# A change to a kernel

A Trainium2 kernel in raw Bass. Each change is traced through the code before it is run; then its result is given, and at the end why.

## The inputs

From the reference program:

~~~python
kernel_name = 'mk_vit_tower_d4_tok_img1024_r4_225faa'
~~~

The reference program's inputs, by name, type and shape:

~~~text
x: float32 [32, 3, 96, 96]
L0_tok_weight: float32 [256, 768]
L0_tok_class_token: float32 [1, 1, 256]
L0_tok_pos_embedding: float32 [1, 1, 256]
L0_attn_Wq: float32 [256, 256]
L0_attn_Wk: float32 [256, 256]
L0_attn_Wv: float32 [256, 256]
L0_attn_u: float32 [16, 16]
L0_attn_v: float32 [16, 16]
L0_attn_Wo: float32 [256, 256]
L0_attn_bo: float32 [256]
L0_ffn_w1: float32 [1024, 256]
L0_ffn_conv_w: float32 [1024, 1, 3]
L0_ffn_conv_b: float32 [1024]
L0_ffn_w2: float32 [256, 1024]
L1_attn_W1: float32 [256, 256]
L1_attn_b1: float32 [256]
L1_attn_W2: float32 [16, 256]
L1_attn_b2: float32 [16]
L1_attn_W3: float32 [16, 256]
L1_attn_b3: float32 [16]
L1_attn_A: float32 [256, 16]
L1_ffn_W1: float32 [4, 256, 1024]
L1_ffn_b1: float32 [4, 1024]
L1_ffn_W2: float32 [4, 1024, 256]
L1_ffn_b2: float32 [4, 256]
L1_ffn_Wu: float32 [256, 1]
L1_ffn_bu: float32 [1]
L2_attn_W_in: float32 [256, 1024]
L2_attn_conv_w: float32 [4, 1, 512]
L2_attn_conv_b: float32 [512]
L2_attn_W_x: float32 [512, 96]
L2_attn_W_dt: float32 [64, 512]
L2_attn_b_dt: float32 [512]
L2_attn_A_log: float32 [512, 16]
L2_attn_D: float32 [512]
L2_attn_W_out: float32 [512, 256]
L2_ffn_router_w: float32 [256, 16]
L2_ffn_gate_w: float32 [16, 256, 256]
L2_ffn_up_w: float32 [16, 256, 256]
L2_ffn_down_w: float32 [16, 256, 256]
L3_attn_w_ln1: float32 [256]
L3_attn_w_ln2: float32 [256]
L3_attn_W_qkvz: float32 [256, 3072]
L3_attn_W_ba: float32 [256, 16]
L3_attn_conv_w: float32 [2048, 4]
L3_attn_dt_bias: float32 [8]
L3_attn_A_log: float32 [8]
L3_attn_gate_norm_w: float32 [128]
L3_attn_W_out: float32 [1024, 256]
L3_attn_W_router: float32 [256, 8]
L3_attn_W_gate_e: float32 [8, 256, 128]
L3_attn_W_up_e: float32 [8, 256, 128]
L3_attn_W_down_e: float32 [8, 128, 256]
L3_ffn_w_ln1: float32 [256]
L3_ffn_Wq: float32 [256, 1024]
L3_ffn_Wkva: float32 [256, 64]
L3_ffn_Wkvb: float32 [32, 512]
L3_ffn_Wo: float32 [1024, 256]
L3_ffn_w_ln2: float32 [256]
L3_ffn_Wgate: float32 [256, 8]
L3_ffn_expert_bias: float32 [8]
L3_ffn_Wg: float32 [8, 256, 128]
L3_ffn_Wu: float32 [8, 256, 128]
L3_ffn_Wd: float32 [8, 128, 256]
L3_ffn_sWg: float32 [1, 256, 128]
L3_ffn_sWu: float32 [1, 256, 128]
L3_ffn_sWd: float32 [1, 128, 256]
~~~

## The kernel

This version passes the check below. Parts that the changes do not touch are left out, as marked.

~~~python
import math
from contextlib import ExitStack
import concourse.bass as bass
import numpy as np
from concourse import mybir
ALU = mybir.AluOpType
ACT = mybir.ActivationFunctionType
F32 = mybir.dt.float32
F32R = mybir.dt.float32r
BF16 = mybir.dt.bfloat16
U32 = mybir.dt.uint32
X = mybir.AxisListType.X
P = 128
B, S, D = 32, 37, 256
G = 3
TT = G * S
NT = 11
T = NT * TT
KC = D // P
NCH = 3
CH = T // NCH
BANK = 512
ROWS = [(0, 96), (96, TT)]
ROUND = 12582912.0
def sems(nc, stack, names):
    made = {n: nc.alloc_semaphore(n) for n in names.split()}
    for sem in made.values():
        nc.gpsimd.nop().then_inc(sem, 1)
    nc.all_engine_barrier()
    stack.callback(lambda: nc.clear_and_free_semaphores(list(made.values())))
    return made
def bufs(nc, stack):
    def sb(name, shape, dt=F32):
        return stack.enter_context(nc.sbuf_tensor(name, shape, dt))
    def ps(name, shape, dt=F32):
        return stack.enter_context(nc.psum_tensor(name, shape, dt))
    return sb, ps
def chain(eng, sem, at=0):
    n = [0]
    def link(ins):
        n[0] += 1
        ins.then_inc(sem, 1)
        eng.wait_ge(sem, at + n[0] + 1)
    link.count = lambda: n[0]
    return link
def flat2(ap):
    return ap.rearrange("p a d -> p (a d)")
def span(i, n):
    return slice(i * n, (i + 1) * n) if isinstance(i, int) else bass.ds(i * n if n > 1 else i, n)
def norm_transpose(nc, name, h, xT, ident, eps, center, w_dram=None, w_plus=0.0, x_tok=None, turn=True,
                   loads=()):
    with ExitStack() as stack:
        sb, ps = bufs(nc, stack)
# ... lines 54 to 61 left out
        half = sb(f"{name}_half", [TT, NT])
# ... lines 63 to 69 left out
        block = stack.enter_context(nc.Block())
        @block.sync
        def _(sp):
            if w_dram is not None:
                sp.dma_start(w[:, :], w_dram).then_inc(s["w_loaded"], 16)
            for dst, src in loads:
                sp.dma_start(dst, src).then_inc(s["loaded"], 16)
            if loads:
                sp.wait_ge(s["loaded"], 16 * len(loads) + 1)
# ... lines 79 to 120 left out
        def _(pool):
            for n, (a, b) in enumerate(halves):
                pool.wait_ge(s["var_ready"], n + 2)
                nc.gpsimd.tensor_tensor(rstd[:, a:b], var[:, a:b], half[:, a:b], ALU.pow).then_inc(s["rstd_ready"], 1)
# ... lines 125 to 161 left out
        sb, ps = bufs(nc, stack)
# ... lines 163 to 169 left out
        ones = sb("tok_ones", [P, P])
# ... lines 171 to 175 left out
        add = sb("tok_addend", [TT, NT, D])
        pos = sb("tok_pos", [TT, D])
        ss = sb("tok_ssb", [TT, NT])
        ms = sb("tok_msb", [TT, NT])
        mx = sb("tok_mx", [TT, NT])
        half = sb("tok_halfb", [TT, NT])
# ... lines 182 to 190 left out
        block = stack.enter_context(nc.Block())
# ... lines 192 to 205 left out
            def squares(g):
                act.wait_ge(s[f"tok_x{g}"], 33)
                for t in range(*parts[g]):
                    if t >= 2:
                        act.wait_ge(s["tok_ss"], t)
                    nc.scalar.activation(junk[:, t % 2, :], x[:, t, :], ACT.Square, accum_out=ss[:, t:t + 1]
                                         ).then_inc(s["tok_ss"], 1)
# ... lines 213 to 329 left out
        sb, ps = bufs(nc, stack)
# ... lines 331 to 360 left out
        pT = sb("a_pTb", [TT, PG, TT])
# ... lines 362 to 367 left out
        block = stack.enter_context(nc.Block())
# ... lines 369 to 432 left out
            def project(i):
                pe.wait_ge(s["a_oT"], i + 2)
                for g in range(PG):
                    m = min(G, H - G * g) * 16
                    last = nc.tensor.matmul(psT[0:TT, 1, 0:D], oT[0:m, g, :], wo[0:m, g, :],
                                            start=(g == 0), stop=(g == PG - 1))
                last.then_inc(s["a_out_mm"], 1)
# ... lines 440 to 622 left out
    SP = S + 2
    with ExitStack() as stack:
        sb, ps = bufs(nc, stack)
# ... lines 626 to 628 left out
        cw = sb("f_cw", [P, FC, 3])
# ... lines 630 to 637 left out
        ones = sb("f_ones_b", [P, P])
# ... lines 639 to 650 left out
        acc = [sb(f"f_acc{u}", [P, B + 1, S]) for u in range(2)]
# ... lines 652 to 661 left out
        block = stack.enter_context(nc.Block())
# ... lines 663 to 676 left out
            def first_tap(c, u):
                act.wait_ge(s["f_hp"], 3 * c + 4)
                act.wait_ge(s["f_silu"], c)
                nc.scalar.activation(acc[u][:, :, :], hp[u][:, :, 0:S], ACT.Identity, scale=flat2(cw[:, span(c, 1), 0:1]),
                                     bias=cb[:, span(c, 1)]).then_inc(s["f_conv1"], 1)
            def silu(c, u):
                act.wait_ge(s["f_conv3"], c + 2)
                nc.scalar.activation(flat2(act1[:, span(c, 1), :]), acc[u][:, :, :].rearrange("p b j -> p (b j)"),
                                     ACT.Silu).then_inc(s["f_silu"], 1)
# ... lines 686 to 867 left out
        _, ps = bufs(nc, stack)
# ... lines 869 to 873 left out
        pp = ps(f"{name}_pp", [P, NBK, BANK])
        block = stack.enter_context(nc.Block())
# ... lines 876 to 887 left out
        def _(dve):
            for m, (a, b) in enumerate(parts):
                dve.wait_ge(s_mm, m + 2)
                nc.vector.tensor_tensor(dst[:, a:b, :],
                                        pp[0:TT, m % NBK, 0:(b - a) * n].rearrange("p (t n) -> p t n", n=n),
                                        bias[:, :].unsqueeze(1).broadcast_to([TT, b - a, n]), ALU.add
                                        ).then_inc(s_done, 1)
def stage_gate1(nc, d, h, xT, ident):
    N = 16
    W = D + 2 * N
    with ExitStack() as stack:
        sb, ps = bufs(nc, stack)
# ... lines 900 to 910 left out
        block = stack.enter_context(nc.Block())
        @block.scalar
        def _(act):
            nc.scalar.activation(e[:, :, :], pre[:, :, 0:D], ACT.Abs).then_inc(s["g_abs"], 1)
            act.wait_ge(s["g_abs"], 2)
            nc.scalar.activation(e[:, :, :], e[:, :, :], ACT.Exp, scale=-1.0).then_inc(s["g_exp"], 1)
            act.wait_ge(s["g_exp"], 2)
            nc.scalar.activation(ln[:, :, :], e[:, :, :], ACT.Ln, bias=1.0).then_inc(s["g_ln"], 1)
# ... lines 919 to 936 left out
        block = stack.enter_context(nc.Block())
        @block.scalar
        def _(act):
            for k in range(KC):
                nc.scalar.activation(xh[:, k, :], xT[:, k, :], ACT.Copy).then_inc(s[f"{name}_high"], 1)
        @block.vector
        def _(dve):
            for k in range(KC):
                dve.wait_ge(s[f"{name}_high"], k + 2)
                nc.vector.tensor_tensor(xl[:, k, :], xT[:, k, :], xh[:, k, :].bitcast(F32), ALU.subtract
                                        ).then_inc(s[f"{name}_low"], 1)
# ... lines 948 to 950 left out
def experts(nc, name, w_dram, w0, gates, xh, xl, h, E, U, FC, gated, up_bias=None):
# ... lines 952 to 956 left out
    WC = BW + (D if biases else 0)
    UP = 3 * FC
# ... lines 959 to 961 left out
    with ExitStack() as stack:
        sb, ps = bufs(nc, stack)
# ... lines 964 to 969 left out
        wh = [sb(f"{name}_whb{u}", [P, WC], F32R) for u in range(U)]
        wl = [sb(f"{name}_wlb{u}", [P, WC], F32R) for u in range(U)]
        HW = (LAG + 1) * 4 * TT if LAG == 1 else T
        hh = sb(f"{name}_hh", [P, FC, HW], F32R)
        hl = sb(f"{name}_hl", [P, FC, HW], F32R)
# ... lines 975 to 981 left out
        block = stack.enter_context(nc.Block())
# ... lines 983 to 1013 left out
        def _(pool):
            with pool.Fori(0, E // U) as i:
                for u in range(U):
                    r, q = raw(i, u)
                    pool.wait_ge(s[f"wh{r}"], q + 2)
                    nc.gpsimd.tensor_tensor(wl[u][:, :], w[r][:, :], wh[u][:, :].bitcast(F32), ALU.subtract
                                            ).then_inc(s[f"split{r}"], 1)
        @block.tensor
        def _(pe):
            def up(i, u, g):
                lo, hi = GROUPS[g]
                N = (hi - lo) * TT
# ... lines 1026 to 1083 left out
        def _(act):
# ... lines 1085 to 1089 left out
            def main(i, u, n):
                g, f = divmod(n, FC)
                lo, hi = GROUPS[g]
                N = (hi - lo) * TT
# ... lines 1094 to 1129 left out
        def _(dve):
# ... lines 1131 to 1148 left out
            def unit(i, u, g, before):
                lo, hi = GROUPS[g]
                N = (hi - lo) * TT
# ... lines 1152 to 1180 left out
def stage_ffn1(nc, d, h, xT, ident):
    E = 4
    with ExitStack() as stack:
        sb, ps = bufs(nc, stack)
# ... lines 1185 to 1200 left out
            def _(act):
                nc.scalar.activation(u[:, :, :], z[:, :, :], ACT.Sigmoid).then_inc(s["e_u"], 1)
# ... lines 1203 to 1218 left out
        xh, xl = (sb(f"e_x{n}", [P, KC, T + 1], F32R) for n in "hl")
# ... lines 1220 to 1236 left out
def stage_scan(nc, d, h, xT, ident):
    DI, R, N, K = 512, 64, 16, 4
    C = DI // P
    SP = S + K - 1
    NB = (B + 1) // NCH
    W = C * CH
    with ExitStack() as stack:
        sb, ps = bufs(nc, stack)
# ... lines 1245 to 1272 left out
            def _(sp):
                sp.wait_ge(s["s_dbl"], NCH + 1)
                for t in range(NCH):
                    for m in range(2):
                        sp.dma_start(bc_dram[t, :, m, :], xdbl[R + m * N:R + (m + 1) * N, t * CH:(t + 1) * CH]
                                     ).then_inc(s["s_bc_out"], 16)
                sp.wait_ge(s["s_bc_out"], 6 * 16 + 1)
# ... lines 1280 to 1307 left out
                def first_tap(c):
                    act.wait_ge(s["s_x"], 3 * c + 4)
                    if c >= 2:
                        act.wait_ge(s["s_xc_done"], c)
                    nc.scalar.activation(acc[c % 2][:, :, :], xp[c % 2][:, :, 0:S], ACT.Identity, scale=cw[:, c, 0:1],
                                         bias=cb[:, c:c + 1]).then_inc(s["s_tap0"], 1)
# ... lines 1314 to 1338 left out
            def _(pool):
                for n in range(2):
                    nc.gpsimd.memset(xp[n][:, :, :], 0.0).then_inc(s["s_edge"], 1)
                for t in range(NCH):
                    pool.wait_ge(s["s_u"], t + 2)
                    lf, ef = (flat2(x[:, t, :, :]) for x in (ln, e))
                    nc.gpsimd.tensor_tensor(lf, lf, ef, ALU.subtract).then_inc(s["s_log"], 1)
# ... lines 1346 to 1398 left out
        with ExitStack() as inner:
            sb2, ps2 = bufs(nc, inner)
            HC, YB, DB = 2, 6, 4
            HW = HC * CH
# ... lines 1403 to 1424 left out
            def slot(t, n):
                bank, half = divmod(n - done[t], 2)
                return po[0:TT, bank, half * D:(half + 1) * D]
            def wide(ap):
# ... lines 1429 to 1450 left out
            def _(act):
                act.wait_ge(s["c_zero"], 2)
                for k, (u, n) in enumerate(at):
# ... lines 1454 to 1456 left out
                    for c in range(HC):
                        last = nc.scalar.activation(da[k % 2][:, c * CH:(c + 1) * CH], delta[:, t, c0 + c, :], ACT.Exp,
                                                    scale=a[:, n, c0 + c:c0 + c + 1])
# ... lines 1460 to 1464 left out
            def _(pool):
# ... lines 1466 to 1475 left out
                def outputs(k):
                    n = at[k][1]
                    pool.wait_ge(s["c_vec"], k + 2)
                    one = wide(st[k % YB][:, :])
# ... lines 1480 to 1489 left out
            def _(pe):
                def project(t, n):
# ... lines 1492 to 1579 left out
def top2_gates(nc, name, logits, gates, iota, ident, E, capacity=None):
    with ExitStack() as stack:
        sb, ps = bufs(nc, stack)
# ... lines 1583 to 1592 left out
        one = sb(f"{name}_one", [2 * E, T])
        pt = ps(f"{name}_pt", [P, NCH, BANK])
        pb = ps(f"{name}_pb", [P, BANK])
        block = stack.enter_context(nc.Block())
        @block.scalar
        def _(act):
            act.wait_ge(s["max"], 2)
            nc.scalar.activation(p[:, :, :], p[:, :, :], ACT.Exp).then_inc(s["exp"], 1)
# ... lines 1601 to 1615 left out
        def _(dve):
            link = chain(dve, s["v"])
            wide = [TT, NT, E]
# ... lines 1619 to 1664 left out
def stage_moe2(nc, d, h, xT, ident):
    E = 16
    capacity = max(1, math.ceil(B * S * 2 / E * 1.25))
    with ExitStack() as stack:
        sb, _ = bufs(nc, stack)
# ... lines 1670 to 1676 left out
        xh, xl = (sb(f"m_x{n}", [P, KC, T + 1], F32R) for n in "hl")
# ... lines 1678 to 1684 left out
def stage_delta(nc, d, h, xT, ident):
    HK, HV, DK, K = 4, 8, 128, 4
    CV = 2 * HK + HV
    NB = (B + 1) // NCH
    SP = S + K - 1
    W2 = HK * TT
    with ExitStack() as stack:
        sb, ps = bufs(nc, stack)
        layer, loads = linear(sb, "dp", d["d_w_ba"], 2 * HV, d["d_b_ba"])
        norm_transpose(nc, "dn", h, xT, ident, 1e-6, False, w_dram=d["d_ln1"], w_plus=1.0, loads=loads)
        ba = sb("d_ba", [TT, NT, 2 * HV])
        projected(nc, "dp", xT, layer, ba)
        mix = sb("d_mix", [P, CV, T])
        beta = sb("d_beta", [TT, NT, HV])
        g = sb("d_g", [TT, NT, HV])
        pT = sb("d_pT", [TT, NT, HV, TT])
# ... lines 1701 to 1744 stand in the diff
                act.wait_ge(s["dc_e"], 2)
                nc.scalar.activation(e[:, :, :], e[:, :, :], ACT.Exp, scale=-1.0).then_inc(s["dc_e"], 1)
                act.wait_ge(s["dc_e"], 3)
# ... lines 1748 to 1783 stand in the diff
                link(nc.vector.tensor_scalar(uu[:, :, :], e[:, :, :], 1.0, None, ALU.add))
                link(nc.vector.scalar_tensor_tensor(uu[:, :, :], uu[:, :, :], -1.0, e[:, :, :], ALU.add, ALU.subtract))
                link(nc.vector.tensor_tensor(ln[:, :, :], ln[:, :, :], uu[:, :, :], ALU.subtract))
                link(nc.vector.scalar_tensor_tensor(ln[:, :, :], ba[:, :, HV:], 0.0, ln[:, :, :], ALU.max, ALU.add))
# ... lines 1788 to 1874 stand in the diff
            pd = [ps2(f"da_pd{u}", [P, 2, BANK]) for u in range(2)]
            pk = [ps2(f"da_pk{u}", [P, 2, BANK]) for u in range(2)]
            block = inner.enter_context(nc.Block())
            wide = [TT, HV, TT]
            @block.sync
            def _(sp):
                sp.dma_start(m[:, :, :], d["d_masks"]).then_inc(s["da_in"], 16)
                sp.wait_ge(s["da_bt"], NCH + 1)
                sp.dma_start(b_dram.rearrange("b h i -> h b i"), bT[:, :].rearrange("h (b i) -> h b i", i=S)
                             ).then_inc(s["da_b_out"], 16)
                for i in range(NT):
                    sp.wait_ge(s["da_kept"], i + 2)
                    for q in range(G):
                        at = slice(q * S, (q + 1) * S)
                        for lo, hi in ((0, 32), (32, S)):
                            sp.dma_start(a_dram[i * G + q, :, lo:hi, :].rearrange("h j i -> j h i"),
                                         am[q * S + lo:q * S + hi, i, :, at]).then_inc(s["da_out"], 16)
                sp.wait_ge(s["da_b_out"], 17)
                sp.wait_ge(s["da_out"], NT * G * 2 * 16 + 1)
            @block.gpsimd
            def _(pool):
                pool.wait_ge(s["da_in"], 17)
                for i in range(NT):
                    if i >= 2:
# ... lines 1899 to 1904 stand in the diff
                for n in range(NCH):
# ... lines 1906 to 1912 stand in the diff
                    if i == 1:
                        pe.wait_ge(s["da_bt"], NCH + 1)
                    if i >= 2:
                        pe.wait_ge(s["da_p"], i)
                    for n in (1, 0):
                        for c in range(HK):
# ... lines 1919 to 1930 left out
            def _(act):
# ... lines 1932 to 1936 left out
                for i in range(NT):
                    act.wait_ge(s["da_dec_mm"], i + 2)
                    if i >= 2:
                        act.wait_ge(s["da_p"], i)
                    nc.scalar.activation(ex[i % 2][:, :, :].rearrange("p (o h) x -> p o (h x)", o=2),
                                         pd[i % 2][0:TT, :, 0:W2], ACT.Exp).then_inc(s["da_exp"], 1)
            @block.vector
            def _(dve):
                dve.wait_ge(s["da_in"], 17)
# ... lines 1946 to 1953 stand in the diff
                    dve.wait_ge(s["da_kk_mm"], i + 2)
                    one = ex[i % 2][:, :, :].rearrange("p (c r) x -> p c r x", r=2)
                    kk = [pk[i % 2][0:TT, n, 0:W2].rearrange("p (c x) -> p c x", x=TT).unsqueeze(2).broadcast_to(rep2)
                          for n in range(2)]
                    nc.vector.tensor_tensor(am[:, i, :, :].rearrange("p (c r) x -> p c r x", r=2), one, kk[1], ALU.mult
                                            ).then_inc(s["da_kept"], 1)
                    nc.vector.tensor_tensor(pT[:, i, :, :].rearrange("p (c r) x -> p c r x", r=2), one, kk[0], ALU.mult
                                            ).then_inc(s["da_p"], 1)
                masked(0)
                for i in range(NT):
                    products(i)
                    if i + 1 < NT:
                        masked(i + 1)
        with ExitStack() as inner:
            sb2, ps2 = bufs(nc, inner)
            s = sems(nc, inner, "di_in di_b_in di_zero di_v di_out")
            NG = B * HV // P
# ... lines 1971 to 1989 left out
            def _(pool):
                nc.gpsimd.memset(tT[:, :, :, :], 0.0).then_inc(s["di_zero"], 1)
                nc.gpsimd.memset(mix[:, 0:HV, :], 0.0).then_inc(s["di_zero"], 1)
                pool.wait_ge(s["di_zero"], 3)
            @block.vector
            def _(dve):
# ... lines 1996 to 2003 left out
                for i in range(1, S):
                    half = i // 2 if i >= 16 else 0
                    blocks = [(0, half or i, 0), (half, i, half)][:2 if half else 1]
                    at, ones = 0, []
                    for lo, hi, j in blocks:
                        n = NG * (hi - lo) * (i - j)
                        one = pr[:, at:at + n].rearrange("p (g c j) -> p g c j", g=NG, c=hi - lo)
# ... lines 2011 to 2016 left out
                    for (lo, hi, j), one in zip(blocks, ones):
                        last = nc.vector.tensor_reduce(tT[:, :, lo:hi, i:i + 1].rearrange("p g c a -> p g (c a)"), one,
                                                       X, ALU.add, negate=True)
                    link(last)
# ... lines 2021 to 2027 stand in the diff
            gw = sb2("do_gw", [TT, DK])
            vb = sb2("do_vbb", [TT, HV, DK])
            ub = sb2("do_ub", [TT, HV, DK])
            sq = sb2("do_sqb", [TT, HV, DK])
            ms = sb2("do_msb", [TT, HV])
            half = sb2("do_halfb", [TT, HV])
# ... lines 2034 to 2038 left out
            wide = [TT, HV, DK]
# ... lines 2040 to 2042 left out
            def _(sp):
                sp.dma_start(wz[:, :, :], d["d_w_z"]).then_inc(s["do_w_in"], 16)
                sp.dma_start(gw[:, :], d["d_gw"]).then_inc(s["do_gw_in"], 16)
                for i in range(NT):
                    if i == 1:
                        sp.dma_start(wo[:, :, :], d["d_w_out"]).then_inc(s["do_w_in"], 16)
                    for q in range(G):
                        at = slice(i * TT + q * S, i * TT + (q + 1) * S)
                        for lo, hi in ((0, 32), (32, S)):
                            sp.dma_start(mix[q * S + lo:q * S + hi, 0:HV, at],
                                         t_dram[i * G + q, :, lo:hi, :].rearrange("h i j -> i h j")
                                         ).then_inc(s[f"do_t{i}"], 16)
            @block.gpsimd
            def _(pool):
# ... lines 2057 to 2063 stand in the diff
                    if i:
                        pe.wait_ge(s["do_c"], i)
                    for c in range(HV):
                        last = nc.tensor.transpose(pv[0:TT, c // 4, (c % 4) * DK:(c % 4 + 1) * DK],
                                                   mix[:, 2 * HK + c, i * TT:(i + 1) * TT], ident[:, :])
# ... lines 2069 to 2102 left out
                def project(i, ahead):
# ... lines 2104 to 2124 left out
            def _(act):
# ... lines 2126 to 2133 left out
                def squares(i):
                    act.wait_ge(s["do_o_mm"], i + 2)
                    act.wait_ge(s["do_ms"], i + 1)
                    nc.scalar.activation(sq[:, :, :], heads(po), ACT.Square).then_inc(s["do_sq"], 1)
# ... lines 2138 to 2152 left out
            def _(dve):
# ... lines 2154 to 2160 left out
                def gate(i):
                    dve.wait_ge(s["do_z"], i + 2)
                    dve.wait_ge(s["do_c_mm"], i + 1)
                    nc.vector.tensor_tensor(core[:, :, :], zs[:, :, :], gw[:, :].unsqueeze(1).broadcast_to(wide),
                                            ALU.mult).then_inc(s["do_g"], 1)
                def mean_square(i):
# ... lines 2167 to 2173 stand in the diff
                    dve.wait_ge(s["do_r"], i + 2)
                    nc.vector.tensor_tensor(core[:, :, :], core[:, :, :], ms[:, :].unsqueeze(2).broadcast_to(wide),
                                            ALU.mult).then_inc(s["do_core"], 1)
                def add(i):
                    dve.wait_ge(s["do_out_mm"], i + 2)
                    nc.vector.tensor_tensor(h[:, i, :], h[:, i, :], pz[0:TT, 0, 0:D], ALU.add).then_inc(s["do_h"], 1)
# ... lines 2180 to 2191 left out
def stage_moe3(nc, d, h, xT, ident):
    with ExitStack() as stack:
        sb, ps = bufs(nc, stack)
        E = 8
# ... lines 2196 to 2202 left out
        xh, xl = (sb(f"d_x{n}", [P, KC, T + 1], F32R) for n in "hl")
        split_x(nc, "dx", xT, xh, xl)
        experts(nc, "de", d["d_w_e"], w0, gates, xh, xl, h, E, 4, 1, True)
def layout_delta(i, o):
# ... lines 2207 to 2209 left out
    o["d_w_ba"] = cols(i["L3_attn_W_ba"], KC)
    o["d_b_ba"] = rep(np.concatenate([np.zeros(8, f), i["L3_attn_dt_bias"]]))
    w = i["L3_attn_W_qkvz"]
    o["d_w_qkv"] = w[:, :2048].reshape(KC, P, 16, P).transpose(2, 1, 0, 3).reshape(16, P, KC * P)
# ... lines 2214 to 2223 stand in the diff
    o["d_masks"] = np.stack([same & (a <= b), same & (a > b), same & (a < b)], 1).astype(f)
    o["d_w_out"] = cols(i["L3_attn_W_out"], 8)
    o["d_gw"] = rep(i["L3_attn_gate_norm_w"])
    o["d_router"] = cols(i["L3_attn_W_router"], KC)
    o["d_w_e"] = np.concatenate([up_cols(i[f"L3_attn_W_{n}_e"]) for n in ("gate", "up", "down")], 2)
def stage_mla(nc, d, h, xT, ident):
    H, HD, NOPE = 16, 64, 32
    C = H * HD // P
    with ExitStack() as stack:
        sb, ps = bufs(nc, stack)
# ... lines 2234 to 2237 left out
        with ExitStack() as inner:
            sb2, ps2 = bufs(nc, inner)
# ... lines 2240 to 2250 left out
            pp = ps2("lp_pp", [P, NCH, BANK])
# ... lines 2252 to 2297 left out
            def _(dve):
                link = chain(dve, s["lp_v"])
                for n, (_, m, _, dst) in enumerate(jobs):
                    one = dst if n else dst[:, :]
# ... lines 2302 to 2314 left out
        with ExitStack() as inner:
            sb2, ps2 = bufs(nc, inner)
            s = sems(nc, inner, "la_in la_zero la_qs la_kx la_lat la_s_mm la_sc la_max la_exp la_sum la_turned la_pT "
                                "la_v_mm la_vc la_mix la_o la_o_mm la_oT la_out_mm la_h la_v")
            QH = 4
            NQ = H // QH
# ... lines 2321 to 2331 left out
            pT = sb2("la_pTb", [TT, H, TT])
# ... lines 2333 to 2341 left out
            def _(sp):
                for dst, src in ((wv[:, :], "l_wv"), (wo[:, :, :], "l_wo"), (neg[:, :], "l_neg")):
                    sp.dma_start(dst, d[src]).then_inc(s["la_in"], 16)
# ... lines 2345 to 2402 left out
            def _(pe):
# ... lines 2404 to 2454 left out
                def project(i):
                    pe.wait_ge(s["la_oT"], i + 2)
                    for n in range(NQ):
                        last = nc.tensor.matmul(psT[0:TT, 1, 0:D], oT[:, n, :], wo[:, n, :], start=(n == 0),
                                                stop=(n == NQ - 1))
                    last.then_inc(s["la_out_mm"], 1)
# ... lines 2461 to 2480 left out
            def _(dve):
# ... lines 2482 to 2497 left out
                def scale(i):
                    dve.wait_ge(s["la_mix"], i + 2)
                    dve.wait_ge(s["la_o_mm"], i + 1)
                    nc.vector.tensor_tensor(o[:, :, :], psM[0:TT, :].rearrange("p (h x) -> p h x", x=NOPE),
                                            inv[:, :].unsqueeze(2).broadcast_to([TT, H, NOPE]), ALU.mult
                                            ).then_inc(s["la_o"], 1)
# ... lines 2504 to 2526 left out
def stage_moe4(nc, d, h, xT, ident):
    with ExitStack() as stack:
        sb, ps = bufs(nc, stack)
        E = 8
# ... lines 2531 to 2536 left out
        one = sb("l_one", [TT, NT, 1])
        projected(nc, "lr", xT, layer, logits)
        top2_gates(nc, "lt", logits, gates, iota, ident, E)
        xh, xl = (sb(f"l_x{n}", [P, KC, T + 1], F32R) for n in "hl")
# ... lines 2541 to 2546 left out
            def _(dve):
                nc.vector.memset(one[:, :, :], 1.0).then_inc(s["l_one_set"], 1)
# ... lines 2549 to 2586 left out
            def _(dve):
                nc.vector.tensor_tensor(h[:, :, :], h[:, :, :], r[:, :, :], ALU.add).then_inc(
                    s[f"{name}_added"], 1)
# ... lines 2590 to 2606 left out
    add = np.zeros((B + 1, S, D), f)
# ... lines 2608 to 2616 left out
        sb, _ = bufs(nc, stack)
        h = sb("h", [TT, NT, D])
        xT = sb("xT", [P, KC, T + 1])
        ident = sb("ident", [P, P])
# ... lines 2621 to 2633 left out
                def _(sp):
                    sp.dma_start(h[:, :, :], h0).then_inc(s["start_h0"], 16)
                    sp.wait_ge(s["start_h0"], 17)
# ... lines 2637 to 2665 left out
~~~

## The check

Each version is built for the chip and then run in the instruction-level simulator with its race detector on. The run must end, and the outputs must be finite and agree with the reference within bounds. A version can fail by a data race, a semaphore race, a deadlock, NaN or inf, wrong values, a read of memory that it has not written, or a refusal by the build. The simulator fills memory that was never written with NaN and refuses most reads of bytes that still belong to an earlier tile.

## Change 1, to the kernel above

~~~diff
--- before.py
+++ after.py
@@ -1701,44 +1701,102 @@
         a_dram = nc.dram_tensor("d_a", (B + 1, HV, S, S), F32, kind="Internal").ap()
         t_dram = nc.dram_tensor("d_t", (B + 1, HV, S, S), F32, kind="Internal").ap()
         b_dram = nc.dram_tensor("d_b", (B + 1, HV, S), F32, kind="Internal").ap()
+        rk = sb("d_rk", [TT, NT, HK])
+        rq = sb("d_rq", [TT, NT, HK])
+        rq2 = sb("d_rq2", [TT, NT, HK])
+        bk = sb("d_bk", [TT, NT, HV])
         with ExitStack() as inner:
             sb2, ps2 = bufs(nc, inner)
-            s = sems(nc, inner, "dc_in dc_edge dc_v dc_v2 dc_beta dc_e dc_ln dc_al "
-                                + " ".join(f"dc_w{u} dc_mm{u} dc_x{u} dc_tap{u} dc_taps{u} dc_done{u}" for u in range(2)))
-            v = s
+            s = sems(nc, inner, "dc_in dc_edge dc_xh dc_xl dc_hi dc_lo dc_mm dc_x dc_tap dc_v dc_taps dc_done dc_sq "
+                                "dc_ss_mm dc_ss dc_half dc_r dc_beta dc_e dc_ln dc_al dc_w0 dc_w1")
+            SQ = 4
             w = [sb2(f"dc_wb{u}", [P, KC * P]) for u in range(2)]
+            wh = [sb2(f"dc_wh{u}", [P, KC * P], F32R) for u in range(2)]
+            wl = [sb2(f"dc_wl{u}", [P, KC * P], F32R) for u in range(2)]
+            xh, xl = (sb2(f"dc_x{n}", [P, KC, T + 1], F32R) for n in "hl")
             cw = sb2("dc_cw", [P, CV, K])
             xp = [sb2(f"dc_xp{u}", [P, B + 1, SP]) for u in range(2)]
             acc = [sb2(f"dc_acc{u}", [P, B + 1, S]) for u in range(2)]
+            sq = [sb2(f"dc_sq{u}", [P, T]) for u in range(SQ)]
+            ones = sb2("dc_ones", [P, 1])
             al = sb2("dc_alb", [TT, HV])
             e = sb2("dc_eb", [TT, NT, HV])
             ln = sb2("dc_lnb", [TT, NT, HV])
             uu = sb2("dc_u", [TT, NT, HV])
+            ss = sb2("dc_ssb", [TT, NT, 2 * HK])
+            half = sb2("dc_halfb", [TT, NT, 2 * HK])
             pp = [ps2(f"dc_pp{u}", [P, NCH, BANK]) for u in range(2)]
+            pq = ps2("dc_pq", [P, BANK])
             block = inner.enter_context(nc.Block())
+            NQ = 2 * HK
             @block.sync
             def _(sp):
                 sp.dma_start(al[:, :], d["d_a_log"]).then_inc(s["dc_in"], 16)
                 sp.dma_start(cw[:, :, :], d["d_cw"]).then_inc(s["dc_in"], 16)
-                with sp.Fori(0, CV // 2) as i:
-                    for u in range(2):
-                        sp.wait_ge(v[f"dc_mm{u}"], i + 1)
-                        sp.dma_start(w[u][:, :], d["d_w_qkv"][bass.ds(2 * i + u, 1)].rearrange("a p n -> p (a n)")
-                                     ).then_inc(v[f"dc_w{u}"], 16)
+                for c in range(CV):
+                    if c >= 2:
+                        sp.wait_ge(s["dc_lo"], c)
+                    sp.dma_start(w[c % 2][:, :], d["d_w_qkv"][c]).then_inc(s[f"dc_w{c % 2}"], 16)
             @block.tensor
             def _(pe):
-                with pe.Fori(0, CV // 2) as i:
-                    for u in range(2):
-                        pe.wait_ge(v[f"dc_w{u}"], i * 16 + 17)
-                        pe.wait_ge(v[f"dc_x{u}"], i + 1)
-                        for t in range(NCH):
-                            for k in range(KC):
-                                last = nc.tensor.matmul(pp[u][:, t, 0:CH], w[u][:, k * P:(k + 1) * P],
-                                                        xT[:, k, t * CH:(t + 1) * CH], start=(k == 0),
-                                                        stop=(k == KC - 1))
-                        last.then_inc(v[f"dc_mm{u}"], 1)
+                def project(c):
+                    u = c % 2
+                    pe.wait_ge(s["dc_lo"], c + 2)
+                    if c >= 2:
+                        pe.wait_ge(s["dc_x"], c)
+                    for t in range(NCH):
+                        at, dst = slice(t * CH, t * CH + CH + 1), pp[u][:, t, 0:CH + 1]
+                        for k in range(KC):
+                            w_hi, w_lo = wh[u][:, k * P:(k + 1) * P], wl[u][:, k * P:(k + 1) * P]
+                            nc.tensor.matmul(dst, w_lo, xh[:, k, at], start=(k == 0), stop=False)
+                            nc.tensor.matmul(dst, w_hi, xl[:, k, at], start=False, stop=False)
+                            last = nc.tensor.matmul(dst, w_hi, xh[:, k, at], start=False, stop=(k == KC - 1))
+                    last.then_inc(s["dc_mm"], 1)
+                def square_sums(c):
+                    pe.wait_ge(s["dc_sq"], c + 2)
+                    for t in range(NT):
+                        last = nc.tensor.matmul(pq[0:TT, t * NQ + c:t * NQ + c + 1], sq[c % SQ][:, t * TT:(t + 1) * TT],
+                                                ones[:, :], start=True, stop=True)
+                    last.then_inc(s["dc_ss_mm"], 1)
+                pe.wait_ge(s["dc_xl"], KC + 1)
+                pe.wait_ge(s["dc_half"], 2)
+                for c in range(CV):
+                    project(c)
+                    if 0 <= c - 3 < NQ:
+                        square_sums(c - 3)
             @block.scalar
             def _(act):
+                def high_weights(c):
+                    u = c % 2
+                    if c >= 2:
+                        act.wait_ge(s["dc_mm"], c)
+                    act.wait_ge(s[f"dc_w{u}"], (c // 2 + 1) * 16 + 1)
+                    nc.scalar.activation(wh[u][:, :], w[u][:, :], ACT.Copy).then_inc(s["dc_hi"], 1)
+                def widened(c):
+                    u = c % 2
+                    act.wait_ge(s["dc_mm"], c + 2)
+                    if c >= 2:
+                        act.wait_ge(s["dc_taps"], c)
+                    nc.scalar.activation(xp[u][:, :, K - 1:SP].rearrange("p (t b) j -> p t b j", t=NCH),
+                                         pp[u][:, :, 0:CH].rearrange("p t (b j) -> p t b j", j=S), ACT.Copy
+                                         ).then_inc(s["dc_x"], 1)
+                    act.wait_ge(s["dc_x"], c + 2)
+                    if c >= 2:
+                        act.wait_ge(s["dc_done"], c)
+                    nc.scalar.activation(acc[u][:, :, :], xp[u][:, :, 0:S], ACT.Copy, scale=cw[:, c, 0:1]
+                                         ).then_inc(s["dc_tap"], 1)
+                def silu(c):
+                    act.wait_ge(s["dc_taps"], c + 2)
+                    nc.scalar.activation(mix[:, c, :], flat2(acc[c % 2][:, :, :]), ACT.Silu).then_inc(s["dc_done"], 1)
+                def squares(c):
+                    act.wait_ge(s["dc_done"], c + 2)
+                    if c >= SQ:
+                        act.wait_ge(s["dc_ss_mm"], c - SQ + 2)
+                    nc.scalar.activation(sq[c % SQ][:, :], mix[:, c, :], ACT.Square).then_inc(s["dc_sq"], 1)
+                high_weights(0)
+                for k in range(KC):
+                    nc.scalar.activation(xh[:, k, :], xT[:, k, :], ACT.Copy).then_inc(s["dc_xh"], 1)
+                high_weights(1)
                 act.wait_ge(s["dc_in"], 33)
                 nc.scalar.activation(al[:, :], al[:, :], ACT.Exp).then_inc(s["dc_al"], 1)
                 nc.scalar.activation(e[:, :, :], ba[:, :, HV:], ACT.Abs).then_inc(s["dc_e"], 1)
@@ -1748,36 +1806,36 @@
                 nc.scalar.activation(ln[:, :, :], e[:, :, :], ACT.Ln, bias=1.0).then_inc(s["dc_ln"], 1)
                 nc.scalar.activation(beta[:, :, :], ba[:, :, 0:HV], ACT.Sigmoid).then_inc(s["dc_beta"], 1)
                 act.wait_ge(s["dc_edge"], 3)
-                def first_tap(i, u):
-                    act.wait_ge(v[f"dc_mm{u}"], i + 2)
-                    act.wait_ge(v[f"dc_taps{u}"], i + 1)
-                    nc.scalar.activation(xp[u][:, :, K - 1:SP].rearrange("p (t b) j -> p t b j", t=NCH),
-                                         pp[u][:, :, 0:CH].rearrange("p t (b j) -> p t b j", j=S), ACT.Copy
-                                         ).then_inc(v[f"dc_x{u}"], 1)
-                    act.wait_ge(v[f"dc_x{u}"], i + 2)
-                    act.wait_ge(v[f"dc_done{u}"], i + 1)
-                    nc.scalar.activation(acc[u][:, :, :], xp[u][:, :, 0:S], ACT.Copy,
-                                         scale=flat2(cw[:, span(2 * i + u, 1), 0:1])).then_inc(v[f"dc_tap{u}"], 1)
-                def silu(i, u):
-                    act.wait_ge(v[f"dc_taps{u}"], i + 2)
-                    nc.scalar.activation(flat2(mix[:, span(2 * i + u, 1), :]), flat2(acc[u][:, :, :]), ACT.Silu
-                                         ).then_inc(v[f"dc_done{u}"], 1)
-                first_tap(0, 0)
-                first_tap(0, 1)
-                silu(0, 0)
-                with act.Fori(1, CV // 2) as i:
-                    first_tap(i, 0)
-                    silu(i - 1, 1)
-                    first_tap(i, 1)
-                    silu(i, 0)
-                silu(CV // 2 - 1, 1)
+                for c in range(CV):
+                    widened(c)
+                    if c + 2 < CV:
+                        high_weights(c + 2)
+                    if c:
+                        silu(c - 1)
+                    if 0 <= c - 2 < NQ:
+                        squares(c - 2)
+                silu(CV - 1)
             @block.gpsimd
             def _(pool):
                 for u in range(2):
                     nc.gpsimd.memset(xp[u][:, :, :], 0.0).then_inc(s["dc_edge"], 1)
+                for c in range(CV):
+                    u = c % 2
+                    pool.wait_ge(s["dc_hi"], c + 2)
+                    nc.gpsimd.tensor_tensor(wl[u][:, :], w[u][:, :], wh[u][:, :].bitcast(F32), ALU.subtract
+                                            ).then_inc(s["dc_lo"], 1)
+                pool.wait_ge(s["dc_ss"], 2)
+                nc.gpsimd.tensor_tensor(flat2(ss[:, :, :]), flat2(ss[:, :, :]), flat2(half[:, :, :]), ALU.pow
+                                        ).then_inc(s["dc_r"], 1)
             @block.vector
             def _(dve):
                 link = chain(dve, s["dc_v"])
+                for k in range(KC):
+                    dve.wait_ge(s["dc_xh"], k + 2)
+                    nc.vector.tensor_tensor(xl[:, k, :], xT[:, k, :], xh[:, k, :].bitcast(F32), ALU.subtract
+                                            ).then_inc(s["dc_xl"], 1)
+                nc.vector.memset(half[:, :, :], -0.5)
+                nc.vector.memset(ones[:, :], 1.0).then_inc(s["dc_half"], 1)
                 dve.wait_ge(s["dc_ln"], 2)
                 dve.wait_ge(s["dc_in"], 33)
                 dve.wait_ge(s["dc_al"], 2)
@@ -1788,87 +1846,32 @@
                 link(nc.vector.tensor_tensor(g[:, :, :], ln[:, :, :],
                                              al[:, :].unsqueeze(1).broadcast_to([TT, NT, HV]), ALU.mult))
                 link(nc.vector.tensor_scalar(g[:, :, :], g[:, :, :], -1.0, None, ALU.mult))
-                with dve.Fori(0, CV // 2) as i:
-                    link2 = chain(dve, s["dc_v2"], 4 * i)
-                    for u in range(2):
-                        dve.wait_ge(v[f"dc_tap{u}"], i + 2)
-                        for k in range(1, K):
-                            ins = nc.vector.scalar_tensor_tensor(acc[u][:, :, :], xp[u][:, :, k:k + S],
-                                                                 flat2(cw[:, span(2 * i + u, 1), k:k + 1]), acc[u][:, :, :], ALU.mult, ALU.add)
-                            link2(ins) if k < K - 1 else ins.then_inc(v[f"dc_taps{u}"], 1)
+                for c in range(CV):
+                    u = c % 2
+                    dve.wait_ge(s["dc_tap"], c + 2)
+                    for k in range(1, K):
+                        ins = nc.vector.scalar_tensor_tensor(acc[u][:, :, :], xp[u][:, :, k:k + S], cw[:, c, k:k + 1],
+                                                             acc[u][:, :, :], ALU.mult, ALU.add)
+                        link(ins) if k < K - 1 else ins.then_inc(s["dc_taps"], 1)
+                    if c == NQ + 3:
+                        dve.wait_ge(s["dc_ss_mm"], NQ + 1)
+                        nc.vector.tensor_scalar(flat2(ss[:, :, :]), pq[0:TT, 0:NT * NQ], 1e-6, None, ALU.add
+                                                ).then_inc(s["dc_ss"], 1)
+                dve.wait_ge(s["dc_r"], 2)
+                dve.wait_ge(s["dc_beta"], 2)
+                nc.vector.tensor_copy(rk[:, :, :], ss[:, :, HK:])
+                nc.vector.tensor_tensor(bk[:, :, :].rearrange("p t (c r) -> p t c r", r=2),
+                                        beta[:, :, :].rearrange("p t (c r) -> p t c r", r=2),
+                                        ss[:, :, HK:].unsqueeze(3).broadcast_to([TT, NT, HK, 2]), ALU.mult)
+                link(nc.vector.tensor_scalar(rq[:, :, :], ss[:, :, 0:HK], DK ** -0.5, None, ALU.mult))
+                link(nc.vector.tensor_tensor(rq2[:, :, :], rq[:, :, :], rq[:, :, :], ALU.mult))
         with ExitStack() as inner:
             sb2, ps2 = bufs(nc, inner)
-            s = sems(nc, inner, "dl_in dl_sq dl_sum dl_ss dl_root dl_r dl_bc_mm dl_bc dl_v")
-            sel = sb2("dl_sel", [P, 8, 8])
-            spread = sb2("dl_spread", [8, 8, P])
-            sq = sb2("dl_sqb", [P, 8, T])
-            ss = sb2("dl_ssb", [8, T])
-            root = sb2("dl_rootb", [8, T])
-            r = sb2("dl_rb", [8, T])
-            pp = ps2("dl_pp", [P, 3, BANK])
-            pb = ps2("dl_pb", [P, 4, BANK])
-            block = inner.enter_context(nc.Block())
-            @block.sync
-            def _(sp):
-                sp.dma_start(sel[:, :, :], d["d_sel"]).then_inc(s["dl_in"], 16)
-                sp.dma_start(spread[:, :, :], d["d_spread"]).then_inc(s["dl_in"], 16)
-            @block.scalar
-            def _(act):
-                for c in range(8):
-                    nc.scalar.activation(sq[:, c, :], mix[:, c, :], ACT.Square).then_inc(s["dl_sq"], 1)
-                for t in range(NCH):
-                    at = slice(t * CH, (t + 1) * CH)
-                    act.wait_ge(s["dl_ss"], t + 2)
-                    nc.scalar.activation(root[:, at], ss[:, at], ACT.Sqrt).then_inc(s["dl_root"], 1)
-            @block.tensor
-            def _(pe):
-                pe.wait_ge(s["dl_in"], 33)
-                for c in range(8):
-                    pe.wait_ge(s["dl_sq"], c + 2)
-                    for t in range(NCH):
-                        last = nc.tensor.matmul(pp[0:8, t, 0:CH], sel[:, c, :], sq[:, c, t * CH:(t + 1) * CH],
-                                                start=(c == 0), stop=(c == 7))
-                last.then_inc(s["dl_sum"], 1)
-                for n in range(8 * NCH):
-                    t, c = divmod(n, 8)
-                    if c == 0:
-                        pe.wait_ge(s["dl_r"], t + 2)
-                    if n >= 4:
-                        pe.wait_ge(s["dl_bc"], n - 2)
-                    nc.tensor.matmul(pb[:, n % 4, 0:CH], spread[:, c, :], r[:, t * CH:(t + 1) * CH], start=True,
-                                     stop=True).then_inc(s["dl_bc_mm"], 1)
-            @block.vector
-            def _(dve):
-                link = chain(dve, s["dl_v"])
-                dve.wait_ge(s["dl_sum"], 2)
-                for t in range(NCH):
-                    nc.vector.tensor_scalar(ss[:, t * CH:(t + 1) * CH], pp[0:8, t, 0:CH], 1e-6, None, ALU.add
-                                            ).then_inc(s["dl_ss"], 1)
-                def inverse_root(t):
-                    at = slice(t * CH, (t + 1) * CH)
-                    dve.wait_ge(s["dl_root"], t + 2)
-                    link(nc.vector.reciprocal(r[:, at], root[:, at]))
-                    link(nc.vector.tensor_tensor(root[:, at], ss[:, at], r[:, at], ALU.mult))
-                    link(nc.vector.tensor_tensor(root[:, at], root[:, at], r[:, at], ALU.mult))
-                    link(nc.vector.tensor_scalar(root[:, at], root[:, at], -0.5, 1.5, ALU.mult, ALU.add))
-                    nc.vector.tensor_tensor(r[:, at], r[:, at], root[:, at], ALU.mult).then_inc(s["dl_r"], 1)
-                def scale(t):
-                    for c in range(8):
-                        n = 8 * t + c
-                        dve.wait_ge(s["dl_bc_mm"], n + 2)
-                        at = mix[:, c, t * CH:(t + 1) * CH]
-                        nc.vector.tensor_tensor(at, at, pb[:, n % 4, 0:CH], ALU.mult).then_inc(s["dl_bc"], 1)
-                inverse_root(0)
-                for t in range(NCH):
-                    if t + 1 < NCH:
-                        inverse_root(t + 1)
-                    scale(t)
-        with ExitStack() as inner:
-            sb2, ps2 = bufs(nc, inner)
-            s = sems(nc, inner, "da_in da_gm da_dec_mm da_kk_mm da_exp da_mask da_kept da_p da_out da_bt_mm da_bt "
+            s = sems(nc, inner, "da_in da_gm da_rm da_dec_mm da_kk_mm da_exp da_mask da_kept da_p da_out da_bt_mm da_bt "
                                 "da_b_out")
             m = sb2("da_masks", [TT, 3, TT])
             gm = [sb2(f"da_gmb{u}", [TT, HV, TT]) for u in range(2)]
+            rm = [sb2(f"da_rmb{u}", [TT, HK, TT]) for u in range(2)]
             ex = [sb2(f"da_ex{u}", [TT, HV, TT]) for u in range(2)]
             am = sb2("da_am", [TT, NT, HV, TT])
             bT = sb2("da_bT", [HV, T])
@@ -1899,6 +1902,10 @@
                         pool.wait_ge(s["da_dec_mm"], i)
                     nc.gpsimd.tensor_tensor(gm[i % 2][:, :, :], g[:, i, :].unsqueeze(2).broadcast_to(wide),
                                             m[:, 0:1, :].broadcast_to(wide), ALU.mult).then_inc(s["da_gm"], 1)
+                    if i >= 2:
+                        pool.wait_ge(s["da_mask"], i)
+                    nc.gpsimd.tensor_tensor(rm[i % 2][:, :, :], rk[:, i, :].unsqueeze(2).broadcast_to([TT, HK, TT]),
+                                            m[:, 0:1, :].broadcast_to([TT, HK, TT]), ALU.mult).then_inc(s["da_rm"], 1)
             @block.tensor
             def _(pe):
                 pe.wait_ge(s["da_in"], 17)
@@ -1906,7 +1913,7 @@
                     for t in range(*GROUPS[n]):
                         a = t - GROUPS[n][0]
                         dst = (pd[1][0:HV, n, a * TT:(a + 1) * TT] if n < 2 else pk[1][0:HV, 0, a * TT:(a + 1) * TT])
-                        last = nc.tensor.transpose(dst, beta[:, t, :], ident[0:TT, 0:TT])
+                        last = nc.tensor.transpose(dst, bk[:, t, :], ident[0:TT, 0:TT])
                     last.then_inc(s["da_bt_mm"], 1)
                 for i in range(NT):
                     u = i % 2
@@ -1946,8 +1953,9 @@
                 rep2 = [TT, HK, 2, TT]
                 def masked(i):
                     dve.wait_ge(s["da_exp"], i + 2)
-                    one = ex[i % 2][:, :, :]
-                    nc.vector.tensor_tensor(one, one, m[:, 0:1, :].broadcast_to(wide), ALU.mult
+                    dve.wait_ge(s["da_rm"], i + 2)
+                    one = ex[i % 2][:, :, :].rearrange("p (c r) x -> p c r x", r=2)
+                    nc.vector.tensor_tensor(one, one, rm[i % 2][:, :, :].unsqueeze(2).broadcast_to(rep2), ALU.mult
                                             ).then_inc(s["da_mask"], 1)
                 def products(i):
                     dve.wait_ge(s["da_mask"], i + 2)
@@ -2021,7 +2029,7 @@
         with ExitStack() as inner:
             sb2, ps2 = bufs(nc, inner)
             s = sems(nc, inner, "do_w_in do_gw_in do_v_mm do_vb do_u_mm do_u do_o_mm do_z_mm "
-                                "do_sq do_ms do_r do_z do_g do_core do_c_mm do_c do_out_mm do_h do_v do_half "
+                                "do_sq do_ms do_r do_z do_g do_core do_c_mm do_c do_out_mm do_h do_v do_half do_pow "
                      + " ".join(f"do_t{i}" for i in range(NT)))
             wz = sb2("do_wz", [P, KC, HV * DK])
             wo = sb2("do_wo", [P, HV, D])
@@ -2057,7 +2065,11 @@
                 pool.wait_ge(s["do_half"], 2)
                 for i in range(NT):
                     pool.wait_ge(s["do_ms"], i + 2)
-                    nc.gpsimd.tensor_tensor(ms[:, :], ms[:, :], half[:, :], ALU.pow).then_inc(s["do_r"], 1)
+                    nc.gpsimd.tensor_tensor(ms[:, :], ms[:, :], half[:, :], ALU.pow).then_inc(s["do_pow"], 1)
+                    pool.wait_ge(s["do_pow"], i + 2)
+                    two = ms[:, :].rearrange("p (c r) -> p c r", r=2)
+                    nc.gpsimd.tensor_tensor(two, two, rq[:, i, :].unsqueeze(2).broadcast_to([TT, HK, 2]), ALU.mult
+                                            ).then_inc(s["do_r"], 1)
             @block.tensor
             def _(pe):
                 def turn_v(i):
@@ -2167,7 +2179,11 @@
                     dve.wait_ge(s["do_sq"], i + 2)
                     dve.wait_ge(s["do_core"], i + 1)
                     link(nc.vector.tensor_reduce(ms[:, :], sq[:, :, :], X, ALU.add))
-                    nc.vector.tensor_scalar(ms[:, :], ms[:, :], 1.0 / DK, 1e-6, ALU.mult, ALU.add).then_inc(s["do_ms"], 1)
+                    two = ms[:, :].rearrange("p (c r) -> p c r", r=2)
+                    link(nc.vector.scalar_tensor_tensor(two, two, 1.0 / DK,
+                                                        rq2[:, i, :].unsqueeze(2).broadcast_to([TT, HK, 2]), ALU.mult,
+                                                        ALU.mult))
+                    nc.vector.tensor_scalar(ms[:, :], ms[:, :], 1e-6, None, ALU.add).then_inc(s["do_ms"], 1)
                 def norm(i):
                     dve.wait_ge(s["do_g"], i + 2)
                     link(nc.vector.tensor_tensor(core[:, :, :], core[:, :, :], heads(po), ALU.mult))
@@ -2214,10 +2230,6 @@
     o["d_w_z"] = cols(w[:, 2048:], KC)
     o["d_cw"] = i["L3_attn_conv_w"].reshape(16, P, 4).transpose(1, 0, 2)
     o["d_a_log"] = rep(i["L3_attn_A_log"])
-    eye = np.eye(8, dtype=f)
-    o["d_sel"] = np.broadcast_to(eye, (P, 8, 8))
-    scale = np.where(np.arange(8) < 4, P ** -0.5, 1.0)
-    o["d_spread"] = np.broadcast_to((eye * scale[None]).astype(f)[:, :, None], (8, 8, P))
     a = np.arange(TT)[:, None]
     b = np.arange(TT)[None, :]
     same = a // S == b // S
~~~

### Trace

1. Hunks in order.
   - Conv block: adds outer `rk`, `rq`, `rq2` [111,11,4] and `bk` [111,11,8]. The loops are unrolled over 16 chunks. Weights and `xT` are split into F32R high and low parts. `sq` ring of 4, `ones`, `ss`, `half` and PSUM `pq` are new.
   - Scalar, Pool and Vector programs of that block are rewritten around `dc_hi`, `dc_lo`, `dc_mm`, `dc_x`, `dc_tap`, `dc_taps`, `dc_done`, `dc_sq`, `dc_ss_mm`, `dc_ss`, `dc_r`.
   - The `dl_` normalising block is removed, so `mix` keeps raw q and k.
   - `da_` block: `rm` ring of 2, semaphore `da_rm`, transposes read `bk`, and `masked` multiplies by `rm`.
   - `do_` block: `do_pow`, a second Pool multiply by `rq`, and `rq2` in `mean_square`.
   - Layout: `d_sel` and `d_spread` are dropped.

2. Weight ring. Semaphores start at 1. The sync queue loads c=0 and 1 freely, and c=2 waits `dc_lo` >= 2, the value after split 0. That split waited `dc_hi` >= 2, so both readers of `w[0]` are finished. The scalar wait is `(c // 2 + 1) * 16 + 1`: 17 for c=0, 33 for c=2, 129 for c=15. Could two transfers share `dc_w0` in flight? Load c+2 needs split c, which needs high_weights(c), which waited the full count of load c. They never overlap.

3. `wh`/`wl` reuse. high_weights(c) waits `dc_mm` >= c, the value after project(c-2). Pool writes `wl[u]` only after `dc_hi` >= c+2, which follows that scalar wait. Project(c) waits `dc_lo` >= c+2. All three users are ordered for c=2, 9 and 15.

4. `xh`/`xl` and the matmul extents. Does column 1221 exist? For t=2 the slice is 814:1222, and `xh` has T+1=1222 columns, filled from all of `xT[:, k, :]`. The split of `xT` at full width is what `split_x` already does on the same buffer; the writer of its last column is in left-out lines. The output is 408 columns, 1632 bytes, inside one bank. Each group starts at k=0 with `w_lo` and stops at k=1, so accumulation is well formed. `pe.wait_ge(s["dc_xl"], KC + 1)` is 3, both halves.

5. `pp` and `xp`. Project(c) for c>=2 waits `dc_x` >= c, which widened(c-2) produces. Widened(c) waits `dc_taps` >= c before overwriting `xp[u]`, and `dc_done` >= c before `acc[u]`. The zero edges come from the Pool memsets, with `act.wait_ge(s["dc_edge"], 3)`. The vector taps wait `dc_tap` >= c+2 and link the intermediate ones. The c=15 trip gives tap 17, taps 17, done 17. Nothing unordered appears.

6. Squares and their sums. squares(j) waits `dc_done` >= j+2, and for j>=4 `dc_ss_mm` >= j-2, the value after square_sums(j-4). The slot is free. square_sums(j) writes columns t*8+j, maximum 87, each with `start=True`. Does a later start destroy earlier columns? The Trainium skill's PSUM page says a first matmul clears written bits, not data. Each column is a complete one-matmul group, so nothing is lost. Output is [111,1] from lhsT [128,111] and rhs [128,1], legal. Banks are 3+3+1=7 of 8.

7. Is there a cycle? At PE trip c the last item is square_sums(c-3), needing squares(c-3) from scalar trip c-1, which needs mm(c-1) and silu(c-2). Scalar trip c needs project(c), behind square_sums(c-4), made at scalar trip c-2. high_weights(c) comes from trip c-2. At c=11 vector waits `dc_ss_mm` >= 9; square_sums(7) follows project(10) and needs squares(7) from scalar trip 9, which depends on taps(8). That is behind vector trip 11, so it resolves. The Pool power waits `dc_ss` after its sixteen splits; the last split needs widened(13), thus taps(11), issued before the vector wait. No circle forms.

8. `half` and `ones`. The half memset has no increment, but the later ones memset on the same strict FIFO vector queue increments `dc_half`, and `dc_ss` comes later still. Pool reads `half` only after `dc_ss`; PE reads `ones` after `dc_half` >= 2. `ss` is written over all 88 columns before the power.

9. Tail of the vector program. It waits `dc_r` and `dc_beta`. `rk` and `bk` have no increment but precede two linked instructions, and their readers are in the next block. `rq` is linked before `rq2` reads it. The `bk` operand shapes are [111,11,4,2], with three free dimensions like the existing `p c r x` operands. All operands begin at partition 0.

10. Mathematics. Partition a is the source position j, column b is i; mask 0 is a <= b. `rm` gives rk_j times the mask, so `ex` carries rk_j. Then `am` times transposed `bk`=beta_i*rk_i reproduces the old row factor. `pT` lacks only rq_i, which scales the output row. Mean square becomes sum/DK*rq2+1e-6, matching the old normalisation; the power times `rq` restores the factor. `rq` includes DK**-0.5, formerly in `d_spread`. Heads 2c and 2c+1 share key head c, matching `(c r)`. Where `vb` is formed is left out; it was not altered. A row with zero q gives 1e-6 to the power -0.5 = 1000, finite.

11. `da_` ordering. rm(i) waits `da_mask` >= i, after masked(i-2); masked(i) waits `da_rm` >= i+2. gm(i) sits behind rm(i-1), needing masked(i-3), which needs exp(i-3). At i=2 it waits masked(0), needing only gm(0), rm(0). At i=10 it needs masked(8). This closes as well.

12. `do_` ordering. mean_square(i) waits `do_core` >= i+1 before writing `ms`; reduce and scale are linked. Pool waits `do_ms` >= i+2, powers, waits `do_pow` >= i+2, multiplies, increments `do_r`. norm(i) waits `do_r` >= i+2. The in-place chain is ordered.

13. Space, in bytes per partition, conv block. Outer: `h` 11264, `xT` 9776, `ident` 512, `mix` 78144, `pT` 39072, `ba`/`beta`/`g`/`bk` 1408, `rk`/`rq`/`rq2` 528, projection about 192: 140896. Inner: w/wh/wl 6144, `xh`+`xl` 19552, `cw` 256, `xp` 10560, `acc` 9768, `sq` 19536, `ones`+`al` 36, e/ln/uu 1056, ss/half 704: 67612. The total is 208508 against about 212,800, leaving about 4,300. Allocations in left-out lines of the main function could eat this, but none is shown. The `da_` block: 63048+140896=203944, below.

14. Removed names. `d_sel` and `d_spread` are read only in the removed block among printed lines. The three-term split drops only the low-low product, as the expert layers do, so values stay close.

15. Weighing. No fault is found. The riskiest new access is the vector read of `pq` at c=11, closed by `dve.wait_ge(s["dc_ss_mm"], NQ + 1)`. The remaining doubt is the narrow SBUF margin and the unseen use of `b_dram` and `beta`. The forecast is a pass.

Verdict before the run: it passes the check (chance of passing: 85 in 100).

### Result

The version was refused by the build.

~~~text
AssertionError: ran out of SBUF while allocating tensor dc_sq2 (dt.float32[128, 1221]); need 4884B, have 4140B (base=225204, top=229344)
  line 2651, in build: stage(nc, d, h, xT, ident)
  line 2595, in stage: part(nc, d, r, xT, ident)
  line 1720, in stage_delta: sq = [sb2(f"dc_sq{u}", [P, T]) for u in range(SQ)]
  line 34, in sb: return stack.enter_context(nc.sbuf_tensor(name, shape, dt))
~~~

## Trying a fix

The build has 4140 bytes left, from 225204 to 229344, when `dc_sq2` needs 4884. The conv tensors through `dc_sq1` take 56048, so that block starts at about 169100. `sq2` and `sq3` (9768) and the later small tensors (1796) need 11564. `SQ = 4` sets this off; a ring of two removes 9768.

The unreached `da_` block has the same slip: masks, `gm`, `rm`, `ex`, `am` and `bT` take 63048, ending at about 232200, about 2850 too high, because `rm` adds 3552 and the outer tensors 880. One `gm` buffer saves 3552, against 1776 for one `rm`. Its Pool write must then wait for the preceding decay matmuls. Aliasing both list entries suits the reader in left-out lines, which likely indexes `gm` by parity.

~~~diff
--- before.py
+++ after.py
@@ -1710,5 +1710,5 @@
             s = sems(nc, inner, "dc_in dc_edge dc_xh dc_xl dc_hi dc_lo dc_mm dc_x dc_tap dc_v dc_taps dc_done dc_sq "
                                 "dc_ss_mm dc_ss dc_half dc_r dc_beta dc_e dc_ln dc_al dc_w0 dc_w1")
-            SQ = 4
+            SQ = 2
             w = [sb2(f"dc_wb{u}", [P, KC * P]) for u in range(2)]
             wh = [sb2(f"dc_wh{u}", [P, KC * P], F32R) for u in range(2)]
@@ -1871,5 +1871,5 @@
                                 "da_b_out")
             m = sb2("da_masks", [TT, 3, TT])
-            gm = [sb2(f"da_gmb{u}", [TT, HV, TT]) for u in range(2)]
+            gm = [sb2("da_gmb", [TT, HV, TT])] * 2
             rm = [sb2(f"da_rmb{u}", [TT, HK, TT]) for u in range(2)]
             ex = [sb2(f"da_ex{u}", [TT, HV, TT]) for u in range(2)]
@@ -1899,6 +1899,6 @@
                 pool.wait_ge(s["da_in"], 17)
                 for i in range(NT):
-                    if i >= 2:
-                        pool.wait_ge(s["da_dec_mm"], i)
+                    if i >= 1:
+                        pool.wait_ge(s["da_dec_mm"], i + 1)
                     nc.gpsimd.tensor_tensor(gm[i % 2][:, :, :], g[:, i, :].unsqueeze(2).broadcast_to(wide),
                                             m[:, 0:1, :].broadcast_to(wide), ALU.mult).then_inc(s["da_gm"], 1)
~~~

The conv block then ends about 2300 bytes below the top and the `da_` block about 700 below. `squares(c)` waits for `square_sums(c - 2)`, which the tensor queue issues before `project(c + 2)`, already awaited by `widened(c + 2)`, so no circle forms. `gm(i)` waits only for the decay matmuls of trip i - 1, whose inputs come earlier. The remaining risks are left-out uses of `gm`, the unseen size of the later blocks, and a hidden value fault. Chance of passing: 85 in 100.

The patched version passed the check.

The pass confirms that the patched version fits SBUF and clears the check; it was not run on a chip. It cures the capacity fault. No run tested the `sq` and `gm` hunks alone, so the overrun of the `da_` block by about 2850 bytes rests on arithmetic. Filling `gm(i)` no longer overlaps the decay matmuls of trip i - 1. How left-out lines index `gm` was a guess, marked likely; no further place shows.

## Why change 1 failed

The rule is capacity: a block's tensors and every tensor still open around it must fit together. Before the change the conv block took 23720 B over an outer base of about 168200, leaving about 37400 B. The change adds 43892 B inside and 880 B outside, 44772 in all. The old `da_` block had only about 1700 B to spare, less than its growth. No wait or ordering bears on this.

On a chip. The build refuses this version, so no program exists and nothing reaches a chip.

The trace in hindsight. Step 13 failed. It set "The total is 208508" against about 212,800 and said that allocations in left-out lines "could eat this, but none is shown". One is shown in use: the printed `ALU.add` of `h[:, :, :]` and `r[:, :, :]` reads a second buffer of `h`'s shape, [111, 11, 256] or 11264 B. The message also names the call `part(nc, d, r, xT, ident)`. Adding it gives 219772, which is about 6,900 over.

The trace's items up to `dc_sq1` sum to 196944. With 16384 B of scratch and 11264 B for `r` they reach 224592, 612 short of the reported base. Of those 612, 352 are a second slip in step 13: it counts `ba`/`beta`/`g`/`bk` as 1408, but `ba` has shape [111, 11, 16] and takes 704 B, so the four take 1760.

Step 13's "203944, below" for the `da_` block is false for the same reason: with `r` it is 215208, also over. The refused build tested no ordering step. The patched version passed with the waits on `squares` and `gm` changed and the rest of the change's waits as they were. Step 15's "No fault is found" fell with step 13. Its doubt about space pointed at the fault, though there was no margin at all, and it still ranked the `pq` read as the riskiest access.

To carry over. When a change adds buffers to an inner block or around it, total every buffer still open from the callers, including ones seen only as operands such as `r`. Repeat the sum for each later block that shares the outer allocations.
